# A change to a kernel

A Trainium2 kernel in raw Bass. Each change is traced through the code before it is run; then its result is given, and at the end why.

## The inputs

The reference program's inputs, by name, type and shape:

~~~text
L0_attn_x: float32 [16, 256, 128]
L0_attn_gamma_in: float32 [128]
L0_attn_Wq: float32 [128, 1024]
L0_attn_Wk: float32 [128, 1024]
L0_attn_Wv: float32 [128, 1024]
L0_attn_gnn_w: float32 [2, 64, 64]
L0_attn_gnn_b: float32 [2, 64]
L0_attn_lin_w: float32 [64, 64]
L0_attn_lin_b: float32 [64]
L0_attn_Wo: float32 [1024, 128]
L0_attn_gamma_out: float32 [128]
L0_ffn_norm_weight: float32 [128]
L0_ffn_router_weight: float32 [8, 128]
L0_ffn_gate_up_weight: float32 [8, 704, 128]
L0_ffn_down_weight: float32 [8, 128, 352]
L0_ffn_residual_alpha: float32 []
~~~

## The kernel

This version passes the check below. Parts that the changes do not touch are left out, as marked.

~~~python
import math
from contextlib import ExitStack
import concourse.bass as bass
from concourse import mybir
P = 128
BATCHES, TOKENS, DIM = 16, 256, 128
HEADS, DHEAD = 16, 64
PAIRS = HEADS // 2
DOUBLES = PAIRS // 2
TILES = TOKENS // P
HD = HEADS * DHEAD
ALL = BATCHES * TOKENS
EXPERTS, HID = 8, 352
CHOICES = 2
SIDE = TILES * CHOICES
EARLY = BATCHES - 2
ROOM = BATCHES * TILES
FIRST = EARLY * SIDE - EXPERTS
STEPS = BATCHES * SIDE + EXPERTS - 1
DONE = EARLY * SIDE + EXPERTS - 1
BINS = 2 * EXPERTS
RING = 8
CHUNK = 4
CHUNKS_OUT = BATCHES * TILES // CHUNK
CHUNKS_DONE = EARLY * TILES // CHUNK
ROWS = ALL * CHOICES
ROW = DIM + 2
ID, SHARE = DIM, DIM + 1
CLEAR = 8
PART = 2 * HID // (BATCHES - 2)
WIDE = 2 * HID - (BATCHES - 3) * PART
SLOT_ROWS = (EXPERTS * ROOM + EXPERTS) * P
CHUNKS = [(c, min(P, HID - c)) for c in range(0, HID, P)]
NC = len(CHUNKS)
EPS_LN, EPS_RMS = 1e-5, 1e-6
MASKED = -3.0e38
SCALE = DHEAD ** -0.5
f32, f32r, bf16, u32 = mybir.dt.float32, mybir.dt.float32r, mybir.dt.bfloat16, mybir.dt.uint32
ALU = mybir.AluOpType
ACT = mybir.ActivationFunctionType
X = mybir.AxisListType.X
assert SLOT_ROWS % (CLEAR * P) == 0 and RING % 2 == 0
class Signal:
    def __init__(self, sem, per):
        self.sem, self.per = sem, per
    def wait(self, engine, turn, k):
        if isinstance(turn, int) and turn < 0:
            return
        engine.wait_ge(self.sem, turn * self.per + k)
def build_program(nc, x, wq, wk, wv, wvT, gnn_w, gnn_b, lin_wT, lin_b, wo, gamma_in, gamma_out,
# ... lines 51 to 53 left out
    def sb(name, shape, dt=f32, where=ctx):
        return where.enter_context(nc.sbuf_tensor(name, shape, dt))
    def sem(name):
        return ctx.enter_context(nc.semaphore(name))
    with ctx:
        bank = [ctx.enter_context(nc.psum_tensor(f"bank{i}", [P, 512], f32)) for i in range(8)]
        x_all = sb("x_all", [P, BATCHES * TILES, DIM])
        y_now = sb("y_now", [P, TILES, DIM])
        ident = sb("ident", [P, P])
        half = sb("half", [P, TILES])
        inv_e = sb("inv_e", [P, TILES])
# ... lines 65 to 108 left out
        tiles_all = sb("tiles_all", [P, EXPERTS])
        done = sb("done", [P, EXPERTS])
        last_step = sb("last_step", [P, EXPERTS])
        gap_to = sb("gap_to", [P, EXPERTS])
        passed_by = sb("passed_by", [P, EXPERTS, EXPERTS])
        taken = sb("taken", [P, EXPERTS, ROOM])
        passed = sb("passed", [P, FIRST, EXPERTS])
        upto_bin = sb("upto_bin", [P, BINS, BINS])
        bin_tiles = sb("bin_tiles", [P, BINS])
        bin_start = sb("bin_start", [P, BINS + 1])
        bin_end = sb("bin_end", [P, BINS])
        bin_gap = sb("bin_gap", [P, BINS])
        bin_next = sb("bin_next", [P, BINS])
        step_f = sb("step_f", [P, 2, STEPS])
        step_expert = sb("step_expert", [P, STEPS], u32)
        step_row = sb("step_row", [P, STEPS], u32)
        zin = sb("zin", [P, RING, ROW])
        gu_lo = sb("gu_lo", [P, EXPERTS, 2 * HID], f32r)
        zin_flat = zin[:, :, :].rearrange("p r d -> p (r d)")
        gu_part = zin_flat[:, 0:EXPERTS * WIDE].rearrange("p (e h) -> p e h", e=EXPERTS)
        gu_top = zin_flat[:, EXPERTS * WIDE:2 * EXPERTS * WIDE].bitcast(f32r).rearrange("p (e h) -> p e h", e=EXPERTS)
        zero = gu_lo[:, :, :].rearrange("p e h -> p (e h)")[:, 0:CLEAR * ROW].bitcast(f32)
        def at(name, shape, dt=f32):
            return sb(name, shape, dt, attn)
        raw = at("raw", [P, 3, HD])
        wvt = at("wvt", [P, PAIRS, P])
        linT = at("linT", [P, P])
        maskf = at("maskf", [P, 2, 2, DHEAD], bf16)
        before_f = at("before_f", [P, P])
        w_hi = at("w_hi", [P, 2, HD], f32r)
        w_lo = at("w_lo", [P, 2, HD], f32r)
        v_hi = at("v_hi", [P, HD], f32r)
        v_lo = at("v_lo", [P, HD], f32r)
        vnat = at("vnat", [P, TILES, HD])
        ea = at("ea", [P, 3, 2, P])
        eb = at("eb", [P, 3, 2, 2 * P])
        deg = at("deg", [P, 3, 4, DHEAD])
        qk = at("qk", [P, 2, 2 * TOKENS])
        gt0 = at("gt0", [P, PAIRS, 2, TOKENS])
        gt1 = at("gt1", [P, PAIRS, 2, P])
        gvT = at("gvT", [P, 4, TOKENS])
        vT = at("vT", [P, PAIRS, TOKENS])
        aT = at("aT", [P, PAIRS, TOKENS])
        f1T = at("f1T", [P, 2, 2 * TOKENS])
        g1 = at("g1", [P, 2, 2, TILES, P])
        z1 = at("z1", [P, 2, 2 * TOKENS])
        z2 = at("z2", [P, 2, 2 * TOKENS])
        f2T = at("f2T", [P, 2, 2 * TOKENS])
        wo_sb = at("wo_sb", [P, PAIRS, P])
        gw = at("gw", [P, 2, P])
        gb = at("gb", [P, 2])
        cy_hi = at("cy_hi", [P, P], f32r)
        cy_lo = at("cy_lo", [P, P], f32r)
        lwo = at("lwo", [P, PAIRS, P])
        pick = at("pick", [P, 2, P], bf16)
        mask = at("mask", [P, 2, TILES, DHEAD], bf16)
        idw = at("idw", [P, 2 * P])
        stat = at("stat", [P, TILES, 6])
        mv_ = at("mv_", [P, TILES, 2])
        ve = at("ve", [P, TILES])
        rstd = at("rstd", [P, TILES])
        xh = at("xh", [P, TILES, DIM])
        xt_hi = at("xt_hi", [P, TOKENS], f32r)
        xt_lo = at("xt_lo", [P, TOKENS], f32r)
        nmax = at("nmax", [P, 3, 4])
        ssum = at("ssum", [P, 3, 4])
        den = at("den", [P, 3, 4])
        rs = at("rs", [P, 3, 4])
        wgt = at("wgt", [P, 3, 4])
        attn.close()
        raw_gu = sb("raw_gu", [P, 2, 2 * HID])
        dn = sb("dn", [P, EXPERTS, NC, DIM])
        gu_hi = sb("gu_hi", [P, EXPERTS, 2 * HID], f32r)
# ... lines 182 to 190 left out
        got = sb("got", [P, BATCHES * TILES, CHOICES, DIM])
# ... lines 192 to 211 left out
        d_w = Signal(sem("d_w"), PAIRS)
        p_deg = Signal(sem("p_deg"), PAIRS)
        p_g = Signal(sem("p_g"), PAIRS)
        s_t, a_gt = Signal(sem("s_t"), PAIRS), Signal(sem("a_gt"), PAIRS)
# ... lines 216 to 246 left out
        w_part, a_top, p_low = Signal(sem("w_part"), 16), Signal(sem("a_top"), 1), Signal(sem("p_low"), 1)
        def xt(t):
            return slice(t * P, (t + 1) * P)
        def tokens(b):
            return bass.ds(b * TILES, TILES)
        SMALL_ALL = 12 * 16
        FOLD_ALL = 6 * 16
        POWERS = (3, 9, 13)
        NORMED = 14
        GAP, ONE_HOT = 3, 7
        TABLE_ROWS, TABLE_FIRST, TABLE_REST = 13, 16, 38
        LOGITS, PLACES = TILES * EXPERTS, (SIDE + 1) * EXPERTS
        AUX_Z, AUX_LOGITS, AUX_PLACES = slice(P, 3 * P), slice(3 * P, 3 * P + TILES * EXPERTS), \
            slice(3 * P + TILES * EXPERTS, 3 * P + TILES * EXPERTS + (SIDE + 1) * EXPERTS)
        SCORE_BANKS = ((1, 5), (4, 6), (3, 2), (0, 5), (3, 0), (5, 4), (6, 5), (6, 3))
        QK_AT = ((3, 0), (3, 0), (2, 0), (0, 0), (4, 0), (0, 0), (1, 0), (4, 0))
        GRAPH_AT = (((1, 0), (6, 0)), ((1, 0), (5, 0)), ((2, 0), (3, 0)), ((0, 0), (2, 0)), ((1, 0), (4, 0)), ((6,
            0), (0, 0)), ((0, 0), (6, 0)), ((2, 0), (4, 0)))
        MIX_AT = ((6, 0), (1, 0), (0, 0), (2, 0), (1, 0), (5, 0), (3, 0), (0, 0))
        DEG_AT = ((6, 256), (1, 256), (0, 256), (2, 256), (1, 256), (5, 256), (3, 256), (0, 256))
# ... lines 267 to 269 left out
        VALUES_AT = ((1, 0), (1, 0), (3, 0), (2, 0))
        VALUES_T_AT = ((3, 0), (4, 0), (0, 0), (4, 0))
        X_T_AT, Z_T_AT, Y_NOW_AT, LOGITS_AT, PLACES_AT = (5, 0), (2, 0), (3, 0), (3, 0), (4, 0)
        def score_bank(n, a):
            return bank[SCORE_BANKS[n][a]][:, :]
        TILE_SCORES = (slice(0, P), slice(P, 3 * P))
        def psum(at_, n):
            return bank[at_[0]][:, at_[1]:at_[1] + n]
        def live(j):
            return 0 <= j < STEPS
        def used_before(j, slot):
            return (j - slot + RING - 1) // RING
        BY_PE, BY_DVE, FINAL = (3, 4, 5), (0, 1, 2, 6), CHUNKS_OUT - 1
        AMONG_STEPS = {STEPS - 1: 0, STEPS: 1, STEPS + 1: 2}
        FINAL_PE = slice(FINAL * CHUNK, FINAL * CHUNK + CHUNK // 2)
        FINAL_DVE = slice(FINAL * CHUNK + CHUNK // 2, CHUNKS_OUT * CHUNK)
        def chunk(k):
            return slice(k * CHUNK, (k + 1) * CHUNK)
        block = ctx.enter_context(nc.Block())
        @block.sync
        def _(sp):
# ... lines 291 to 300 left out
            for h in range(2):
                at_ = slice(h * DHEAD, (h + 1) * DHEAD)
                sp.dma_start(linT[at_, at_], lin_wT).then_inc(w_fold, 16)
                sp.dma_start(lb[at_, :], lin_b).then_inc(w_fold, 16)
            for h in range(2):
                at_ = slice(h * DHEAD, (h + 1) * DHEAD)
                for l in range(2):
                    sp.dma_start(gw[at_, l, at_], gnn_w[l]).then_inc(w_small, 16)
                    sp.dma_start(gb[at_, l:l + 1], gnn_b[l:l + 1, :].rearrange("o d -> d o")).then_inc(w_small, 16)
            for dst, src in ((normw[:, :], norm_w), (rtT[:, :], routerT),
                             (gout[:, :], gamma_out.to_broadcast([P, DIM])),
                             (alph[:, :], alpha.to_broadcast([P, 1]))):
                sp.dma_start(dst, src).then_inc(w_small, 16)
            sp.dma_start(x_all[:, 2 * TILES:, :], xv[:, 2 * TILES:, :]).then_inc(w_x, 16)
# ... lines 315 to 326 left out
            def part_load(b):
                sp.dma_start(gu_part, guT[:, :, bass.ds((b - 1) * PART, WIDE)].rearrange("e p h -> p e h")).then_inc(
                    w_part.sem, 16)
# ... lines 330 to 338 left out
            def fetch(k):
                t = slice(k * CHUNK, (k + 1) * CHUNK)
                sp.dma_start(got[:, t, :, :], pv[:, t, :, :]).then_inc(w_got[k], 16)
            def store(t, by, n):
                sp.wait_ge(by, n)
                sp.dma_start(ov[:, t, :], x_all[:, t, :]).then_inc(w_out, 16)
            def all_rows(j):
                for slot in range(RING):
                    sp.wait_ge(w_row[slot], 16 * used_before(j, slot))
            def load(j, row):
                if j >= RING:
                    sp.wait_ge(w_row[j % RING], 16 * (j // RING))
                sp.dma_start(zin[:, j % RING, :], slots[bass.ds(row, P), :]).then_inc(w_zin[j % RING], 16)
# ... lines 352 to 379 left out
        def _(pool):
# ... lines 381 to 383 left out
            nc.gpsimd.memset(linT[:, :], 0.0).then_inc(k_pads, 1)
            nc.gpsimd.memset(ident[:, :], 0.0)
            nc.gpsimd.memset(maskf[:, :, :, :], 0.0)
            nc.gpsimd.memset(pick[:, :, :], 0.0)
            nc.gpsimd.memset(idw[:, :], 0.0).then_inc(k_shape, 1)
            pool.wait_ge(k_shape, 1)
            nc.gpsimd.affine_select(out=ident[:, :], in_=ident[:, :], compare_op=ALU.not_equal, fill=1.0,
                                    base=0, pattern=[[-1, P]], channel_multiplier=1)
            nc.gpsimd.affine_select(out=maskf[:, :, :, :], in_=maskf[:, :, :, :], compare_op=ALU.is_ge, fill=MASKED,
                                    base=0, pattern=[[-DHEAD, 2], [-1, 2], [-1, DHEAD]],
                                    channel_multiplier=1).then_inc(k_ident, 1)
            def more_constants():
                nc.gpsimd.affine_select(out=idw[:, P:2 * P], in_=idw[:, P:2 * P], compare_op=ALU.not_equal, fill=1.0,
                                        base=0, pattern=[[-1, P]], channel_multiplier=1).then_inc(k_idw, 1)
            def low_values():
                pool.wait_ge(k_high, 3)
                for h in range(2):
                    cols = slice(h * 512, (h + 1) * 512)
                    nc.gpsimd.tensor_tensor(v_lo[:, cols], raw[:, 2, cols], v_hi[:, cols].bitcast(f32),
                                            ALU.subtract).then_inc(k_vlow, 1)
            def late_constants():
# ... lines 405 to 407 left out
                nc.gpsimd.memset(before_f[:, :], 1.0)
                nc.gpsimd.memset(upto[:, :, :], 1.0)
                nc.gpsimd.memset(ones_bf[:, :], 1.0)
                nc.gpsimd.memset(eq_bf[:, :, :], 0.0).then_inc(k_shape, 1)
                pool.wait_ge(k_shape, 2)
                nc.gpsimd.memset(bin_next[:, EXPERTS - 1:EXPERTS], 1.0 - EXPERTS)
                nc.gpsimd.memset(bin_next[:, BINS - 1:], 0.0)
                nc.gpsimd.memset(bin_start[:, BINS:], float(EXPERTS * ROOM))
                nc.gpsimd.affine_select(out=upto_bin[:, :, :], in_=upto_bin[:, :, :], compare_op=ALU.is_ge, fill=0.0,
                                        base=0, pattern=[[1, BINS], [-1, BINS]], channel_multiplier=0)
                nc.gpsimd.affine_select(out=before_f[:, :], in_=before_f[:, :], compare_op=ALU.is_gt, fill=0.0,
                                        base=0, pattern=[[1, P]], channel_multiplier=-1)
                nc.gpsimd.affine_select(out=upto[:, :, :], in_=upto[:, :, :], compare_op=ALU.is_ge, fill=0.0,
                                        base=0, pattern=[[1, EXPERTS], [-1, EXPERTS]], channel_multiplier=0)
                nc.gpsimd.iota(zero[:, :].rearrange("p (r d) -> p r d", d=ROW)[:, :, ID].bitcast(u32),
                               pattern=[[1, CLEAR]], base=ROWS, channel_multiplier=CLEAR)
                nc.gpsimd.iota(ids[:, :, :], pattern=[[CHOICES, BATCHES * TILES], [1, CHOICES]], base=0,
                               channel_multiplier=BATCHES * TILES * CHOICES)
                for o, by, base in ((iot, 1, 0), (first_row, ROOM * P, 0), (next_row, ROOM * P, 0), (tile_from, P, 0),
                                    (tile_to, P, P), (step_no, 1, 0)):
                    last = nc.gpsimd.iota(o[:, :], pattern=[[by, o.shape[1]]], base=base, channel_multiplier=0,
                                          allow_small_or_imprecise_dtypes=True)
                last.then_inc(k_consts, 1)
            def deviation(b, step, d_step):
                d_ln.wait(pool, b, d_step)
                nc.gpsimd.tensor_tensor(rstd[:, :], ve[:, :], half[:, 0:TILES], ALU.pow).then_inc(p_ln.sem, 1)
            def graph(b, n):
                s = n % 3
                d_w.wait(pool, b, n + 1)
                nc.gpsimd.tensor_tensor(ea[:, s], ea[:, s],
                                        wgt[:, s, 0:2].unsqueeze(2).to_broadcast([P, 2, P]), ALU.mult)
                nc.gpsimd.tensor_tensor(eb[:, s], eb[:, s],
                                        wgt[:, s, 2:4].unsqueeze(2).to_broadcast([P, 2, 2 * P]),
                                        ALU.mult).then_inc(p_g.sem, 1)
            def degrees(b, n):
                s = n % 3
                nc.gpsimd.tensor_tensor(deg[:, s], den[:, s, :].unsqueeze(2).to_broadcast([P, 4, DHEAD]),
                                        rs[:, s, :].unsqueeze(2).to_broadcast([P, 4, DHEAD]),
                                        ALU.mult).then_inc(p_deg.sem, 1)
            def token_power(p, i):
                d_st.wait(pool, p, POWERS[i])
                nc.gpsimd.tensor_tensor(rs4[:, :], ve4[:, :], half[:, :], ALU.pow).then_inc(p_st.sem, 1)
            def scatter(p, c):
                nc.gpsimd.indirect_dma_start(slots, bass.IndirectOffsetOnAxis(ap=row_now[:, c:c + 1], axis=0),
                                             z4[:, c, :], None).then_inc(z_free.sem, 16)
            def scatters(p):
                d_pl.wait(pool, p, 5)
                nc.gpsimd.tensor_tensor(hold[:, 2:3], half[:, 0:1], half[:, 1:2], ALU.mult)
                for c in range(SIDE):
                    scatter(p, c)
            def rows_out(j):
                d_zout.wait(pool, j, 1)
                nc.gpsimd.indirect_dma_start(
                    pairs, bass.IndirectOffsetOnAxis(ap=zin[:, j % RING, ID:ID + 1].bitcast(u32), axis=0),
                    zout[:, j % RING, :], None, bounds_check=ROWS - 1, oob_is_err=False).then_inc(w_row[j % RING], 16)
            def gate_up_low(b):
                a_top.wait(pool, b, 0)
                nc.gpsimd.tensor_tensor(gu_lo[:, :, bass.ds((b - 1) * PART, WIDE)], gu_part, gu_top.bitcast(f32),
                                        ALU.subtract).then_inc(p_low.sem, 1)
            def shares_ratio(p):
                d_ch.wait(pool, p, GAP)
                nc.gpsimd.tensor_tensor(ratio[:, :], inv_e[:, :], gap[:, :], ALU.pow).then_inc(a_ratio.sem, 1)
            def batch(b, before, routed, after):
                if after is not None:
                    deviation(b + 1, 0, 3)
                if routed is not None:
                    gate_up_low(b - 1)
                graph(b, 0)
                degrees(b, 0)
                graph(b, 1)
                graph(b, 2)
                degrees(b, 1)
                graph(b, 3)
                degrees(b, 2)
                degrees(b, 3)
                graph(b, 4)
                degrees(b, 4)
                graph(b, 5)
                if after is not None:
                    deviation(b + 1, 1, 7)
                degrees(b, 5)
                d_e.wait(pool, b, 7)
                degrees(b, 6)
                graph(b, 6)
                graph(b, 7)
                degrees(b, 7)
                if before is not None:
                    token_power(b - 1, 0)
                if routed is not None:
                    scatters(b - 2)
                if before is not None:
                    token_power(b - 1, 1)
                if routed is not None:
                    z_free.wait(pool, routed, z_free.per)
                if before is not None:
                    token_power(b - 1, 2)
# ... lines 504 to 510 left out
            p_g.wait(pool, 0, PAIRS)
            p_deg.wait(pool, 0, PAIRS)
            p_ln.wait(pool, 1, 2)
            pool.wait_ge(k_low, 2)
# ... lines 515 to 525 left out
            for j in range(STEPS + 2):
# ... lines 527 to 543 left out
                if live(j - 2):
                    rows_out(j - 2)
        @block.tensor
        def _(pe):
            def product(o, st, mo, first, last, **more):
                nc_mm = nc.tensor.matmul
                return nc_mm(o, st, mo, start=first, stop=last, **more)
            def product3(o, st_hi, st_lo, mo_hi, mo_lo, first=True, last=True, **more):
                product(o, st_hi, mo_lo, first, False, **more)
                product(o, st_lo, mo_hi, False, False, **more)
                return product(o, st_hi, mo_hi, False, last, **more)
            def folded_lin(part):
                if part == 0:
                    pe.wait_ge(w_fold, FOLD_ALL)
                else:
                    pe.wait_ge(k_kept, 1)
                for g in range(4 * part, 4 * part + 4):
                    mm = product(bank[7][:, (g % 4) * P:(g % 4 + 1) * P], linT[:, :], wo_sb[:, g, :], True, True)
                mm.then_inc(k_fold, 1)
            def folded_rest():
                pe.wait_ge(k_kept, 2)
                for g in range(PAIRS):
                    product(bank[7][:, 0:P], wvt[:, g, :], wo_sb[:, g, :], g == 0, g == PAIRS - 1)
                for g in range(PAIRS):
                    mm = product(bank[7][:, P:P + 1], wo_sb[:, g, :], lb[:, :], g == 0, g == PAIRS - 1)
                mm.then_inc(k_fold, 1)
            def x_transposed(b):
                d_ln.wait(pe, b, 8)
                for t in range(TILES):
                    mm = nc.tensor.transpose(psum(X_T_AT, TOKENS)[:, xt(t)], xh[:, t, :], ident[:, :])
                mm.then_inc(s_xt.sem, 1)
            def values(b, c):
                t, h = c % 2, c // 2
                if isinstance(b, int) and b == 0 and c == 0:
                    pe.wait_ge(k_vlow, 2)
                cols = slice(h * 512, (h + 1) * 512)
                product3(psum(VALUES_AT[c], 512), xt_hi[:, xt(t)], xt_lo[:, xt(t)],
                         v_hi[:, cols], v_lo[:, cols]).then_inc(s_v.sem, 1)
            def queries_keys(b, n):
                if n == 0:
                    a_xt.wait(pe, b, 1)
                    d_xt.wait(pe, b, 1)
                cols = slice(n * P, (n + 1) * P)
                o = psum(QK_AT[n], 2 * TOKENS)
                product3(o[:, 0:TOKENS], w_hi[:, 0, cols], w_lo[:, 0, cols], xt_hi[:, :], xt_lo[:, :])
                product3(o[:, TOKENS:], w_hi[:, 1, cols], w_lo[:, 1, cols],
                         xt_hi[:, :], xt_lo[:, :]).then_inc(s_qk.sem, 1)
            def scores(b, n):
                a_qk.wait(pe, b, n + 1)
                q, k = qk[:, n % 2, 0:TOKENS], qk[:, n % 2, TOKENS:]
                for h in range(2):
                    for a in range(2):
                        rows = slice(a * DHEAD, (a + 1) * DHEAD)
                        diagonal = score_bank(n, a).rearrange("p (t j) -> p t j", t=TILES)
                        product(diagonal[:, :, h * DHEAD:(h + 1) * DHEAD], pick[rows, h, :],
                                mask[rows, h, :, :], h == 0, False, skip_group_check=True)
                for t in (1, 0):
                    for a in range(2):
                        rows = slice(a * DHEAD, (a + 1) * DHEAD)
                        mm = product(score_bank(n, a)[:, TILE_SCORES[t]], q[rows, xt(t)], k[rows, 0:(t + 1) * P],
                                     False, True, skip_group_check=True)
                mm.then_inc(s_s.sem, 1)
            def values_transposed(b, i):
                a_v.wait(pe, b, 2 * (i // 2) + 2)
                o = psum(VALUES_T_AT[i], 512)
                for m in range(2):
                    n = 2 * i + m
                    for t in range(TILES):
                        mm = nc.tensor.transpose(o[:, m * TOKENS + t * P:m * TOKENS + (t + 1) * P],
                                                 vnat[:, t, n * P:(n + 1) * P], ident[:, :])
                mm.then_inc(s_vt.sem, 1)
            def transposes(b, n):
                s = n % 3
                p_g.wait(pe, b, n + 1)
                left, right = psum(GRAPH_AT[n][0], 2 * TOKENS), psum(GRAPH_AT[n][1], 2 * P)
                for a in range(2):
                    nc.tensor.transpose(left[:, a * TOKENS:a * TOKENS + P], ea[:, s, a, :], ident[:, :])
                    nc.tensor.transpose(left[:, a * TOKENS + P:(a + 1) * TOKENS], eb[:, s, a, 0:P], ident[:, :])
                for a in range(2):
                    mm = nc.tensor.transpose(right[:, a * P:(a + 1) * P], eb[:, s, a, P:], ident[:, :])
                mm.then_inc(s_t.sem, 1)
            def mixed(o, left, n):
                for tile, moving, cols in ((0, gt0, slice(0, TOKENS)), (1, gt1, slice(P, TOKENS))):
                    for a in range(2):
                        rows = slice(a * DHEAD, (a + 1) * DHEAD)
                        mm = product(o[rows, cols], left(tile, a), moving[:, n, a, :], tile == 0,
                                     tile == 1, skip_group_check=True)
                return mm
            def differences(b, n):
                a_gt.wait(pe, b, n + 1)
                mixed(psum(MIX_AT[n], TOKENS), lambda t, a: vnat[:, t, n * P + a * DHEAD:n * P + (a + 1) * DHEAD],
                      n).then_inc(s_d.sem, 1)
            def degrees(b, n):
                p_deg.wait(pe, b, n + 1)
                for t in range(TILES):
                    mm = nc.tensor.transpose(
                        psum(DEG_AT[n], TOKENS)[:, xt(t)],
                        deg[:, n % 3, 2 * t:2 * t + 2, :].rearrange("p a c -> p (a c)"), ident[:, :])
                mm.then_inc(s_deg.sem, 1)
            def output_natural(b, o):
                d_yT.wait(pe, b, 1)
                for t in range(TILES):
                    mm = nc.tensor.transpose(o[:, xt(t)], yT[:, xt(t)], ident[:, :])
                mm.then_inc(s_yn.sem, 1)
            def layer1(b, d):
                if isinstance(b, int) and b == 0 and d == 0:
                    pe.wait_ge(w_small, SMALL_ALL)
                a_d.wait(pe, b, 2 * d + 2)
                o = psum(L1_AT[d], 2 * TOKENS)
                for m in range(2):
                    mm = product(o[:, m * TOKENS:(m + 1) * TOKENS], gw[:, 0, :], gvT[:, 2 * (d % 2) + m, :],
                                 True, True)
                mm.then_inc(s_f1.sem, 1)
            def layer2_in(b, d):
                a_f1.wait(pe, b, d + 1)
                for i in range(2 * TILES):
                    mm = product(psum(L2_IN_AT[d], 512)[:, xt(i)], f1T[:, d % 2, xt(i)], gw[:, 1, :], True, True)
                mm.then_inc(s_g1.sem, 1)
            def layer2(b, d):
                a_g1.wait(pe, b, d + 1)
                for m in range(2):
                    mm = mixed(psum(L2_AT[d], 512)[:, m * TOKENS:(m + 1) * TOKENS],
                               lambda t, a: g1[:, d % 2, m, t, a * DHEAD:(a + 1) * DHEAD], 2 * d + m)
                mm.then_inc(s_h2.sem, 1)
            def output_start(b):
                if isinstance(b, int) and b == 0:
                    pe.wait_ge(k_cy, 2)
                product3(bank[7][:, 0:TOKENS], cy_hi[:, :], cy_lo[:, :], xt_hi[:, :], xt_lo[:, :], last=False)
            def output_graph(b, n):
                a_f2.wait(pe, b, n // 2 + 1)
                product(bank[7][:, 0:TOKENS], lwo[:, n, :],
                        f2T[:, n // 2 % 2, n % 2 * TOKENS:(n % 2 + 1) * TOKENS], False,
                        n == PAIRS - 1).then_inc(s_og.sem, 1)
            def output_attended(b, n):
                d_a.wait(pe, b, n + 1)
                mm = product(bank[7][:, 0:TOKENS], wo_sb[:, n, :], aT[:, n, :], False, False)
            def batch(b, before, routed, after):
                a_v.wait(pe, b, 1)
# ... lines 682 to 818 left out
            def tokens_transposed(p, o):
                d_st.wait(pe, p, NORMED)
                for t in range(TILES):
                    mm = nc.tensor.transpose(o[:, xt(t)], z4[:, t, 0:DIM], ident[:, :])
                mm.then_inc(s_zt.sem, 1)
            def logits(p, o):
                if isinstance(p, int) and p == BATCHES - 1:
                    pe.wait_ge(d_zt, 1)
                else:
                    a_zt.wait(pe, p, 1)
                for t in range(TILES):
                    mm = product(o[:, t * EXPERTS:(t + 1) * EXPERTS], zT[:, xt(t)], rtT[:, :], True, True)
                mm.then_inc(s_lg.sem, 1)
            def places(p, o):
                d_ch.wait(pe, p, ONE_HOT)
                o = o.rearrange("p (c e) -> p c e", e=EXPERTS)
                product(o, before_bf[:, :], eq_bf[:, :, :], True, False, skip_group_check=True)
                for c in range(SIDE):
                    mm = product(o[:, c + 1:, :], ones_bf[:, :],
                                 eq_bf[:, c:c + 1, :].to_broadcast([P, SIDE - c, EXPERTS]), False, c == SIDE - 1,
                                 skip_group_check=True)
                mm.then_inc(s_pre.sem, 1)
            expert_reg = [pe.alloc_register(f"expert{i}") for i in range(4)]
            def load_expert(j):
                pe.load([expert_reg[j % 4]], step_expert[0:1, j:j + 1])
                return pe.snap(expert_reg[j % 4], min_val=0, max_val=EXPERTS - 1)
            def slots_transposed(j):
                pe.wait_ge(w_zin[j % RING], 16 * (j // RING + 1))
                nc.tensor.transpose(bank[4][:, 0:P], zin[:, j % RING, 0:DIM], ident[:, :]).then_inc(s_tz.sem, 1)
            def sorted_gate_up(j, e):
                d_zlo.wait(pe, j, 1)
                if j >= 2:
                    d_hid.wait(pe, j - 2, 1)
                def half_of(w, part):
                    return w[:, bass.ds(e, 1), part * HID:(part + 1) * HID].rearrange("p o h -> p (o h)")
                for part in range(2):
                    mm = product3(bank[2 * part + j % 2][:, 0:HID], sz_hi[:, j % 2, :], sz_lo[:, j % 2, :],
                                  half_of(gu_hi, part), half_of(gu_lo, part))
                    mm.then_inc(s_gu.sem, 1)
            def hidden_transposed(j):
                d_hid.wait(pe, j, 1)
                if j >= 2:
                    a_ht.wait(pe, j - 2, 1)
                for c in range(NC):
                    mm = nc.tensor.transpose(bank[5 + j % 2][:, xt(c)], shid[:, j % 2, xt(c)], ident[:, :])
                mm.then_inc(s_ht.sem, 1)
            def routed(k):
                p, last = BATCHES - 2, BATCHES - 1
                if k == 0:
                    logits(p, bank[7][:, AUX_LOGITS])
                if k == 4:
                    places(p, bank[7][:, AUX_PLACES])
                if k == 19:
                    tokens_transposed(last, bank[7][:, AUX_Z])
                if k == 21:
                    logits(last, bank[7][:, AUX_LOGITS])
                if k == 25:
                    places(last, bank[7][:, AUX_PLACES])
            def sorted_down(j, e):
                a_ht.wait(pe, j, 1)
                if j >= 1:
                    d_zout.wait(pe, j - 1, 1)
                routed(j)
                for c in range(NC):
                    mm = product(bank[7][:, 0:DIM], shT[:, j % 2, c, :],
                                 dn[:, bass.ds(e, 1), c, :].rearrange("p o d -> p (o d)"), c == 0, c == NC - 1)
                mm.then_inc(s_down.sem, 1)
            def output_rest(b):
                output_graph(b, 4)
                output_attended(b, 3)
                output_attended(b, 4)
                output_graph(b, 5)
                output_graph(b, 6)
                output_attended(b, 5)
                output_attended(b, 6)
                output_attended(b, 7)
                output_graph(b, 7)
# ... lines 896 to 941 left out
            def total(t, k, n):
                pe.wait_ge(w_got[k], 16)
                if n >= 4:
                    pe.wait_ge(a_sum, n - 3)
                o = bank[n % 4][:, 0:(t.stop - t.start) * DIM]
                product(o, ident[:, :], got[:, t, 0, :], True, False)
                product(o, ident[:, :], got[:, t, 1, :], False, False)
                product(o, ident[:, :], x_all[:, t, :], False, True).then_inc(s_sum, 1)
            for n, k in enumerate(BY_PE):
                total(chunk(k), k, n)
# ... lines 952 to 954 left out
            def copy(o, i, **more):
                return nc.scalar.activation(o, i, ACT.Copy, **more)
            def high_weights():
                for n, o, scale in ((0, w_hi[:, 0, :], 1.0), (1, w_hi[:, 1, :], SCALE), (2, v_hi[:, :], 1.0)):
                    act.wait_ge(w_raw[n], 16)
                    copy(o, raw[:, n, :], scale=scale).then_inc(k_high, 1)
            def folded_lin(part):
                act.wait_ge(k_fold, part + 1)
                copy(lwo[:, 4 * part:4 * part + 4, :],
                     bank[7][:, :].rearrange("p (g n) -> p g n", g=4)).then_inc(k_kept, 1)
            def x_high(b):
                s_xt.wait(act, b, 1)
                copy(xt_hi[:, :], psum(X_T_AT, TOKENS), scale=gin[:, :]).then_inc(a_xt.sem, 1)
            def values(b, c):
                s_v.wait(act, b, c + 1)
                t, h = c % 2, c // 2
                copy(vnat[:, t, h * 512:(h + 1) * 512], psum(VALUES_AT[c], 512)).then_inc(a_v.sem, 1)
            def queries_keys(b, n):
                s_qk.wait(act, b, n + 1)
                copy(qk[:, n % 2, :], psum(QK_AT[n], 2 * TOKENS)).then_inc(a_qk.sem, 1)
            def exps(b, n, a):
                d_max.wait(act, b, 2 * n + 1 + a)
                s = n % 3
                for t, e in ((0, ea), (1, eb)):
                    i = 2 * t + a
                    done = nc.scalar.activation(e[:, s, a, :], score_bank(n, a)[:, TILE_SCORES[t]], ACT.Exp,
                                                bias=nmax[:, s, i:i + 1], accum_out=ssum[:, s, i:i + 1])
                done.then_inc(a_exp.sem, 1)
            def values_transposed(b, i):
                s_vt.wait(act, b, i + 1)
                copy(vT[:, 2 * i:2 * i + 2, :],
                     psum(VALUES_T_AT[i], 512).rearrange("p (n i) -> p n i", n=2)).then_inc(a_vt.sem, 1)
            def graph(b, n):
                s_t.wait(act, b, n + 1)
                copy(gt0[:, n, :, :], psum(GRAPH_AT[n][0], 2 * TOKENS).rearrange("p (a i) -> p a i", a=2))
                copy(gt1[:, n, :, :],
                     psum(GRAPH_AT[n][1], 2 * P).rearrange("p (a i) -> p a i", a=2)).then_inc(a_gt.sem, 1)
            def mixed_values(b, n):
                d_a.wait(act, b, n + 1)
                copy(gvT[:, n % 4, :], psum(MIX_AT[n], TOKENS)).then_inc(a_d.sem, 1)
            def gelu1(b, d):
                if isinstance(b, int) and b == 0 and d == 0:
                    act.wait_ge(w_small, SMALL_ALL)
                d_z1.wait(act, b, d + 1)
                nc.scalar.activation(f1T[:, d % 2, :], z1[:, d % 2, :], ACT.Gelu,
                                     bias=gb[:, 0:1]).then_inc(a_f1.sem, 1)
            def layer2_in(b, d):
                s_g1.wait(act, b, d + 1)
                copy(g1[:, d % 2, :, :, :],
                     psum(L2_IN_AT[d], 512).rearrange("p (m t d) -> p m t d", m=2, t=TILES)).then_inc(a_g1.sem, 1)
            def gelu2(b, d):
                d_z2.wait(act, b, d + 1)
                nc.scalar.activation(f2T[:, d % 2, :], z2[:, d % 2, :], ACT.Gelu,
                                     bias=gb[:, 1:2]).then_inc(a_f2.sem, 1)
            def gate_up_top(b):
                w_part.wait(act, b, 0)
                copy(gu_top, gu_part).then_inc(a_top.sem, 1)
            def gate_up_high(e):
                act.wait_ge(w_gu[e % 2], 16 * (e // 2 + 1))
                if e == 0:
                    s_qk.wait(act, BATCHES - 1, PAIRS)
                    s_v.wait(act, BATCHES - 1, 4)
                copy(gu_hi[:, e, :], raw_gu[:, e % 2, :]).then_inc(k_gu_hi, 1)
# ... lines 1018 to 1111 left out
            def tokens_transposed(p, o):
                s_zt.wait(act, p, 1)
                copy(zT[:, :], o, scale=normw[:, :]).then_inc(a_zt.sem, 1)
            def shares_ratio(p):
                d_ch.wait(act, p, GAP)
                nc.scalar.activation(ratio[:, :], gap[:, :], ACT.Exp, scale=-1.0).then_inc(a_ratio.sem, 1)
            def slots_high(j):
                s_tz.wait(act, j, 1)
                if j >= 2:
                    s_gu.wait(act, 2 * (j - 2), 2)
                copy(sz_hi[:, j % 2, :], bank[4][:, 0:P], scale=normw[:, :]).then_inc(a_zh.sem, 1)
            def silu(j):
                s_gu.wait(act, 2 * j, 1)
                if j >= 2:
                    d_hid.wait(act, j - 2, 1)
                nc.scalar.activation(ssg[:, j % 2, :], bank[j % 2][:, 0:HID], ACT.Silu).then_inc(a_silu.sem, 1)
            def hidden_transposed(j):
                s_ht.wait(act, j, 1)
                if j >= 2:
                    s_down.wait(act, j - 2, 1)
                copy(shT[:, j % 2, :, :],
                     bank[5 + j % 2][:, 0:NC * P].rearrange("p (c n) -> p c n", c=NC)).then_inc(a_ht.sem, 1)
            def sorted_stage():
                nc.scalar.activation(warm[:, :], half[:, 0:1], ACT.Silu)
                slots_high(0)
                slots_high(1)
                for j in range(STEPS + 1):
                    if live(j):
                        silu(j)
                    if live(j + 2):
                        slots_high(j + 2)
                    if live(j - 1):
                        hidden_transposed(j - 1)
# ... lines 1145 to 1158 left out
            def total(t, n):
                act.wait_ge(s_sum, n + 1)
                copy(x_all[:, t, :], bank[n % 4][:, 0:(t.stop - t.start) * DIM].rearrange(
                    "p (t d) -> p t d", d=DIM)).then_inc(a_sum, 1)
# ... lines 1163 to 1166 left out
        def _(dve):
            V = nc.vector
            def low_weights(n):
                dve.wait_ge(k_high, n + 1)
                V.scalar_tensor_tensor(w_lo[:, n, :], raw[:, n, :], (1.0, SCALE)[n], w_hi[:, n, :].bitcast(f32),
                                       ALU.mult, ALU.subtract).then_inc(k_low, 1)
            def mask_casts(a):
                dve.wait_ge(k_ident, 1)
                rows = slice(a * DHEAD, (a + 1) * DHEAD)
                V.tensor_copy(pick[rows, 0, 0:DHEAD], ident[rows, rows])
                V.tensor_copy(pick[rows, 1, DHEAD - 1:P - 1], ident[rows, rows])
                V.tensor_copy(pick[rows, 1, 0:DHEAD - 1],
                              ident[rows, a * DHEAD:a * DHEAD + 1].to_broadcast([DHEAD, DHEAD - 1]))
                done = V.tensor_copy(mask[rows, :, :, :],
                                 maskf[rows, a, :, :].unsqueeze(2).to_broadcast([DHEAD, 2, TILES, DHEAD]))
                if a == 1:
                    done.then_inc(k_casts, 1)
            def before_cast():
                dve.wait_ge(k_consts, 1)
                V.tensor_copy(before_bf[:, :], before_f[:, :]).then_inc(k_casts, 1)
            def folded_values():
                dve.wait_ge(k_fold, 3)
                V.tensor_copy(yb[:, :], bank[7][:, P:P + 1])
                V.tensor_copy(cy_hi[:, :], bank[7][:, 0:P]).then_inc(k_cy, 1)
                dve.wait_ge(k_cy, 1)
                V.tensor_tensor(cy_lo[:, :], bank[7][:, 0:P], cy_hi[:, :].bitcast(f32),
                                ALU.subtract).then_inc(k_cy, 1)
            def small_weights():
                dve.wait_ge(w_small, SMALL_ALL)
                V.tensor_scalar(alph[:, :], alph[:, :], -0.5, 2.0, ALU.max, ALU.min).then_inc(k_alph, 1)
                dve.wait_ge(k_alph, 1)
            def wait_ahead(signal, turn, k):
                signal.wait(dve, turn, k)
                V.memset(hold[:, 0:1] if signal is d_ln else hold[:, 1:2], 0.0)
            def stats(b, src, step):
                for t in range(TILES):
                    done = V.bn_stats(stat[:, t, :], src(t))
                done.then_inc(d_ln.sem, 1)
            def aggregate(b, step):
                wait_ahead(d_ln, b, step)
                for t in range(TILES):
                    done = V.bn_aggr(mv_[:, t, :], stat[:, t, :])
                done.then_inc(d_ln.sem, 1)
                d_ln.wait(dve, b, step + 1)
                V.tensor_scalar(ve[:, :], mv_[:, :, 1], EPS_LN, None, ALU.add).then_inc(d_ln.sem, 1)
            def normalise(b, step, power, o, src):
                p_ln.wait(dve, b, power)
                for t in range(TILES):
                    done = V.tensor_scalar(o[:, t, :], src(t), mv_[:, t, 0:1], rstd[:, t:t + 1],
                                           ALU.subtract, ALU.mult)
                done.then_inc(d_ln.sem, 1)
            def x_tile(b):
                return lambda t: x_all[:, bass.ds(b * TILES + t, 1), :].rearrange("p o d -> p (o d)")
# ... lines 1220 to 1233 left out
            def x_low(b):
                a_xt.wait(dve, b, 1)
                V.scalar_tensor_tensor(xt_lo[:, :], psum(X_T_AT, TOKENS), gin[:, :],
                                       xt_hi[:, :].bitcast(f32), ALU.mult, ALU.subtract).then_inc(d_xt.sem, 1)
            def maxima(b, n, a):
                s_s.wait(dve, b, n + 1)
                for t in range(TILES):
                    i = 2 * t + a
                    done = V.tensor_reduce(nmax[:, n % 3, i:i + 1], score_bank(n, a)[:, TILE_SCORES[t]], X, ALU.max,
                                           negate=True)
                done.then_inc(d_max.sem, 1)
            def adjacency(b, n):
                s = n % 3
                a_exp.wait(dve, b, 2 * n + 2)
                V.reciprocal(rs[:, s, :], ssum[:, s, :])
                for a in range(2):
                    V.scalar_tensor_tensor(ea[:, s, a, :], ident[:, :], ssum[:, s, a:a + 1], ea[:, s, a, :],
                                           ALU.mult, ALU.max, accum_out=den[:, s, a:a + 1])
                for a in range(2):
                    done = V.scalar_tensor_tensor(eb[:, s, a, :], idw[:, :], ssum[:, s, 2 + a:3 + a],
                                                  eb[:, s, a, :], ALU.mult, ALU.max,
                                                  accum_out=den[:, s, 2 + a:3 + a])
                done.then_inc(d_e.sem, 1)
            def weights(b, n):
                s = n % 3
                d_e.wait(dve, b, n + 1)
                V.reciprocal(wgt[:, s, :], den[:, s, :]).then_inc(d_w.sem, 1)
            def difference(b, n):
                s_d.wait(dve, b, n + 1)
                V.tensor_tensor(aT[:, n, :], psum(MIX_AT[n], TOKENS), vT[:, n, :], ALU.subtract).then_inc(d_d.sem, 1)
            def attended(b, n):
                d_d.wait(dve, b, n + 1)
                V.tensor_tensor(aT[:, n, :], psum(DEG_AT[n], TOKENS), aT[:, n, :], ALU.mult).then_inc(d_a.sem, 1)
            def output_bias(b):
                s_og.wait(dve, b, PAIRS)
                V.tensor_scalar(yT[:, :], bank[7][:, 0:TOKENS], yb[:, :], None, ALU.add).then_inc(d_yT.sem, 1)
            def output_kept(b, o):
                s_yn.wait(dve, b, 1)
                V.tensor_copy(y_now[:, :, :],
                              o.rearrange("p (t d) -> p t d", t=TILES)).then_inc(d_y.sem, 1)
            def layer1_out(b, d):
                s_f1.wait(dve, b, d + 1)
                V.tensor_tensor(z1[:, d % 2, :].rearrange("p (n i) -> p n i", n=2),
                                psum(L1_AT[d], 2 * TOKENS).rearrange("p (n i) -> p n i", n=2), vT[:, 2 * d:2 * d + 2, :],
                                ALU.add).then_inc(d_z1.sem, 1)
            def layer2_out(b, d):
                s_h2.wait(dve, b, d + 1)
                V.tensor_tensor(z2[:, d % 2, :], psum(L2_AT[d], 512), f1T[:, d % 2, :],
                                ALU.add).then_inc(d_z2.sem, 1)
            def batch(b, before, routed, after):
# ... lines 1284 to 1313 left out
                adjacency(b, 2)
                p_deg.wait(dve, b, 1)
                adjacency(b, 3)
                difference(b, 0)
# ... lines 1318 to 1325 left out
                maxima(b, 5, 1)
                p_deg.wait(dve, b, 2)
                adjacency(b, 4)
                if before is not None:
# ... lines 1330 to 1334 left out
                weights(b, 4)
                p_deg.wait(dve, b, 3)
                adjacency(b, 5)
                maxima(b, 6, 1)
# ... lines 1339 to 1414 left out
                def __init__(self, steps, turn, n):
                    self.steps, self.turn, self.n = steps, turn, n
                def done(self, ins):
                    self.n += 1
                    ins.then_inc(self.steps.sem, 1)
                def ready(self):
                    self.steps.wait(dve, self.turn, self.n)
                def ready_ahead(self):
                    wait_ahead(self.steps, self.turn, self.n)
            def norm_tokens(p, step):
                now = tokens(p)
                x1 = x_all[:, now, :]
                def tile(whole, t):
                    return whole[:, bass.ds(p * TILES + t, 1), :].rearrange("p o d -> p (o d)")
                def y(t):
                    return y_now[:, t, :]
                def x(t):
                    return tile(x_all, t)
                def moments(src, s):
                    if s.n:
                        s.ready_ahead()
                    for t in range(TILES):
                        last = V.bn_stats(st4[:, t, :], src(t))
                    s.done(last)
                def variances(s):
                    s.ready_ahead()
                    for t in range(TILES):
                        last = V.bn_aggr(mv4[:, t, :], st4[:, t, :])
                    s.done(last)
                    s.ready()
                    s.done(V.tensor_scalar(ve4[:, :], mv4[:, :, 1], EPS_LN, None, ALU.add))
                def normalised(src, s, power):
                    p_st.wait(dve, p, power)
                    for t in range(TILES):
                        last = V.tensor_scalar(t4[:, t, :], src(t), mv4[:, t, 0:1], rs4[:, t:t + 1],
                                               ALU.subtract, ALU.mult)
                    s.done(last)
# ... lines 1452 to 1459 left out
                elif step == 3:
                    s = Steps(d_st, p, 4)
                    s.ready()
                    s.done(V.tensor_tensor(t4[:, :, :], t4[:, :, :],
                                           gout[:, :].unsqueeze(1).to_broadcast([P, TILES, DIM]), ALU.mult))
                elif step == 4:
                    s = Steps(d_st, p, 5)
# ... lines 1467 to 1488 left out
                elif step == 11:
# ... lines 1490 to 1492 left out
                    for t in range(TILES):
                        V.tensor_scalar(both[:, :, t, 0:DIM],
                                        t4[:, t, :].unsqueeze(1).to_broadcast([P, CHOICES, DIM]),
                                        rs4[:, t:t + 1], None, ALU.mult)
                    for r in range(CHOICES):
# ... lines 1498 to 1500 left out
            def take_logits(p, o):
                s_lg.wait(dve, p, 1)
                Steps(d_ch, p, 0).done(V.tensor_copy(lg[:, :, :], o.rearrange("p (t e) -> p t e", t=TILES)))
            def choose(p, part):
# ... lines 1505 to 1522 left out
                elif part == 'hot':
                    s = Steps(d_ch, p, 5)
                    s.ready()
                    for r in range(CHOICES):
                        last = V.tensor_tensor(eq[:, r, :, :], iot[:, :].unsqueeze(1).to_broadcast([P, TILES, EXPERTS]),
                                               topf[:, :, r:r + 1].to_broadcast([P, TILES, EXPERTS]), ALU.is_equal)
                    s.done(last)
                    s.ready()
# ... lines 1531 to 1533 left out
                    def w(r):
                        return z4[:, r * TILES:(r + 1) * TILES, SHARE]
# ... lines 1536 to 1545 left out
            def take_places(p, o):
                s_pre.wait(dve, p, 1)
                V.tensor_copy(pre_sb[:, :, :], o.rearrange("p (c e) -> p c e", e=EXPERTS)).then_inc(d_pre, 1)
            def place_tokens(p, part):
                if part == 0:
                    dve.wait_ge(d_pre, p + 1)
                    s = Steps(d_pl, p, 0)
                    s.done(V.tensor_tensor(place[:, :, :], pre_sb[:, 0:SIDE, :],
                                           next_row[:, :].unsqueeze(1).to_broadcast([P, SIDE, EXPERTS]), ALU.add))
                    s.ready()
                    s.done(V.tensor_tensor(place[:, :, :], place[:, :, :],
# ... lines 1557 to 1565 left out
            class Table:
                def __init__(self, n):
                    self.n = n
                def then(self, ins):
                    self.n += 1
                    ins.then_inc(d_tab, 1)
                def ready(self):
                    dve.wait_ge(d_tab, self.n)
                def tiles_of(self, o, edge, compare):
                    self.then(V.tensor_tensor(taken[:, :, :], used[:, :].unsqueeze(2).to_broadcast([P, EXPERTS, ROOM]),
                                              edge[:, :].unsqueeze(1).to_broadcast([P, EXPERTS, ROOM]), compare))
                    self.ready()
                    self.then(V.tensor_reduce(o[:, :], taken[:, :, :], X, ALU.add))
                    self.ready()
                def counts(self):
                    self.ready()
                    self.then(V.tensor_tensor(used[:, :], next_row[:, :], first_row[:, :], ALU.subtract))
                    self.ready()
            REST = STEPS - FIRST
            def table_first(i):
# ... lines 1586 to 1591 left out
                if i == 1:
                    t = Table(3)
                    t.ready()
                    t.then(V.tensor_tensor(passed_by[:, :, :], upto[:, :, :],
                                           tiles_full[:, :].unsqueeze(1).to_broadcast([P, EXPERTS, EXPERTS]),
                                           ALU.mult))
                    t.ready()
# ... lines 1599 to 1690 left out
            def slots_low(j):
                a_zh.wait(dve, j, 1)
                V.scalar_tensor_tensor(sz_lo[:, j % 2, :], bank[4][:, 0:P], normw[:, :],
                                       sz_hi[:, j % 2, :].bitcast(f32), ALU.mult, ALU.subtract).then_inc(d_zlo.sem, 1)
            def sorted_hidden(j):
                s_gu.wait(dve, 2 * j, 2)
                a_silu.wait(dve, j, 1)
                if j >= 2:
                    s_ht.wait(dve, j - 2, 1)
                V.tensor_tensor(shid[:, j % 2, 0:HID], bank[2 + j % 2][:, 0:HID], ssg[:, j % 2, :],
                                ALU.mult).then_inc(d_hid.sem, 1)
            def slots_out(j):
                s_down.wait(dve, j, 1)
                if j >= RING:
                    dve.wait_ge(w_row[j % RING], 16 * (j // RING))
                V.tensor_scalar(zout[:, j % RING, :], bank[7][:, 0:DIM], zin[:, j % RING, SHARE:SHARE + 1], None,
                                ALU.mult).then_inc(d_zout.sem, 1)
            def last_transposed(o):
                s_zt.wait(dve, BATCHES - 1, 1)
                V.tensor_scalar(zT[:, :], o, normw[:, :], None, ALU.mult).then_inc(d_zt, 1)
            def taken_from_bank(k):
                p, last = BATCHES - 2, BATCHES - 1
                if k == 0:
                    take_logits(p, bank[7][:, AUX_LOGITS])
                if k == 4:
                    take_places(p, bank[7][:, AUX_PLACES])
                if k == 19:
                    last_transposed(bank[7][:, AUX_Z])
                if k == 21:
                    take_logits(last, bank[7][:, AUX_LOGITS])
                if k == 25:
                    take_places(last, bank[7][:, AUX_PLACES])
# ... lines 1723 to 1736 left out
            def total(t, k, n):
                dve.wait_ge(w_got[k], 16)
                V.tensor_tensor(got[:, t, 0, :], got[:, t, 0, :], got[:, t, 1, :], ALU.add).then_inc(d_part, 1)
                dve.wait_ge(d_part, n + 1)
                V.tensor_tensor(x_all[:, t, :], x_all[:, t, :], got[:, t, 0, :], ALU.add).then_inc(d_sum, 1)
# ... lines 1742 to 1784 left out
def kernel(**inputs):
# ... lines 1786 to 1798 left out
    args = {n: nc.dram_tensor(f"in_{n}", v.shape, f32, kind="ExternalInput").ap() for n, v in given.items()}
    slots = nc.dram_tensor("slots", (SLOT_ROWS, ROW), f32, kind="Internal").ap()
    pairs = nc.dram_tensor("pairs", (ROWS + CLEAR * P, DIM), f32, kind="Internal").ap()
    out = nc.dram_tensor("out", (ALL, DIM), f32, kind="ExternalOutput").ap()
# ... lines 1803 to 1806 left out
~~~

## The check

Each version is built for the chip and then run in the instruction-level simulator with its race detector on. The run must end, and the outputs must be finite and agree with the reference within bounds. A version can fail by a data race, a semaphore race, a deadlock, NaN or inf, wrong values, a read of memory that it has not written, or a refusal by the build. The simulator fills memory that was never written with NaN and refuses most reads of bytes that still belong to an earlier tile.

## Change 1, to the kernel above

~~~diff
--- before.py
+++ after.py
@@ -142,7 +142,7 @@
         vnat = at("vnat", [P, TILES, HD])
         ea = at("ea", [P, 3, 2, P])
         eb = at("eb", [P, 3, 2, 2 * P])
-        deg = at("deg", [P, 3, 4, DHEAD])
+        deg = at("deg", [P, 3, 4])
         qk = at("qk", [P, 2, 2 * TOKENS])
         gt0 = at("gt0", [P, PAIRS, 2, TOKENS])
         gt1 = at("gt1", [P, PAIRS, 2, P])
@@ -441,9 +441,7 @@
                                         ALU.mult).then_inc(p_g.sem, 1)
             def degrees(b, n):
                 s = n % 3
-                nc.gpsimd.tensor_tensor(deg[:, s], den[:, s, :].unsqueeze(2).to_broadcast([P, 4, DHEAD]),
-                                        rs[:, s, :].unsqueeze(2).to_broadcast([P, 4, DHEAD]),
-                                        ALU.mult).then_inc(p_deg.sem, 1)
+                nc.gpsimd.tensor_tensor(deg[:, s, :], den[:, s, :], rs[:, s, :], ALU.mult).then_inc(p_deg.sem, 1)
             def token_power(p, i):
                 d_st.wait(pool, p, POWERS[i])
                 nc.gpsimd.tensor_tensor(rs4[:, :], ve4[:, :], half[:, :], ALU.pow).then_inc(p_st.sem, 1)
@@ -638,7 +636,7 @@
                 for t in range(TILES):
                     mm = nc.tensor.transpose(
                         psum(DEG_AT[n], TOKENS)[:, xt(t)],
-                        deg[:, n % 3, 2 * t:2 * t + 2, :].rearrange("p a c -> p (a c)"), ident[:, :])
+                        deg[:, n % 3, 2 * t:2 * t + 2].unsqueeze(2).to_broadcast([P, 2, DHEAD]), ident[:, :])
                 mm.then_inc(s_deg.sem, 1)
             def output_natural(b, o):
                 d_yT.wait(pe, b, 1)
~~~

### Trace

1. The hunks, in order.
 - Hunk 1: `deg` goes from `[P, 3, 4, DHEAD]` to `[P, 3, 4]` in the `attn` region, 3072 bytes per partition to 48.
 - Hunk 2: the Pool `degrees` writes four products per partition from `den` and `rs`. `p_deg` still rises by 1.
 - Hunk 3: the PE `degrees` transposes `deg[:, n % 3, 2*t:2*t+2]`, broadcast to `[P, 2, DHEAD]`, into `DEG_AT[n]`. `s_deg` is untouched.

2. Values. Before, `deg[p, s, i, c] = den[p, s, i] * rs[p, s, i]` for all 64 c. Index i is `2 * t + a`, as in `maxima`, `exps` and `adjacency`. For n=0, t=0 the new operand gives i=0 for 64 columns and i=1 for 64. For t=1 it gives i=2 and 3. For n=4, slot 1, and n=7, slot 1, the columns are the same. After transposition, row a*64+c of the bank holds the product for head a. `attended` multiplies `aT` rows in that same layout. The fp32 product is bit-identical, so no value changes.

3. Does the Pool write cover all that PE reads? It writes `deg[:, s, :]`, four floats. PE reads floats 0:2 for t=0 and 2:4 for t=1 of the same slot, after `p_deg.wait(pe, b, n + 1)`. The increment sits on the producing instruction, and for GPSIMD that fires once all eight cores' writes have landed. Nothing unwritten is read.

4. Inputs of the Pool product. `graph(b, n)` waits `d_w` at n+1. `weights` waits `d_e` at n+1 before issuing the reciprocal that raises `d_w`, so `den` and `rs` are complete. The one early case, `degrees(b, 6)` ahead of `graph(b, 6)`, has `d_e.wait(pool, b, 7)` in front. The next writer of the slot, `adjacency(b, 3)`, still follows `p_deg.wait(dve, b, 1)`; pairs 4 and 5 follow 2 and 3 likewise. No wait or increment was removed.

5. Reuse of a `deg` slot. Pool writes slot 0 for n=0, 3, 6; PE reads n=0 before n=3 is written? For n=6: `d_e` at 7 needs `a_exp`, which needs `d_max`, which needs `s_s` at 7 from PE's `scores(6)`. Matmuls complete in program order, so earlier PE reads are done if `degrees(3)` is issued before `scores(6)`. The PE `batch` order is left out, but the change leaves the order of accesses to each slot as it was. Each slot is still a disjoint range, now 16 bytes, so slots do not begin to overlap.

6. Moved addresses. `attn.close()` lets later buffers reuse the region, so shrinking `deg` slides everything after it down by about 3 KiB. Could `gu_hi`, guarded only by `s_qk` and `s_v`, now hit something else?
 - Sizes from the region start: `raw` to 12288, `wvt` 16384, `linT` 16896, `maskf` 17408, `before_f` 17920, `w_hi` 26112, `w_lo` 34304, `v_hi` 38400, `v_lo` 42496, `vnat` 50688, `ea` 53760, `eb` 59904, then `deg`.
 - Overlay: `raw_gu` to 5632, `dn` 17920, `gu_hi` 40448.
 All three end inside `v_lo`, well before `deg`, so what they cover is unchanged.

7. The buffers of the unprinted lines 182 to 190 start at 40448, and `got` (32768 bytes) follows. `got` may land over `qk`, `gt0` and `gt1`, whose placement shifts. Its loads are the `fetch` calls for pair rows, which the expert steps produce, and those consume routed tokens after attention. The exact waits are left out, and the printed code shows no early write there.

8. Is the Pool instruction legal? Both inputs and output are SBUF fp32 `[P, 4]`, with partitions from dim 0. PSUM is not touched.

9. Is the PE operand legal? Dim 0 remains the partition with its full step; the later dims have steps 1 and 0, counts 2 and 64, 128 columns. The pattern is an ordinary step/count list, with alignment to 4 bytes. Fast weight load does not apply to fp32. A zero-step broadcast already feeds PE as a moving operand in `places`; here it enters a transpose as `in_`. Other printed transposes pass 2-D inputs, and this one passes three dims against a 2-D `[P, P]` output slice. The Trainium skill does not say whether the builder compares ranks. The element counts agree, 128 by 128. This remains an open risk of refusal.

10. PSUM side: output dtype fp32, bank `DEG_AT[n]`, columns 256:512, same writes and same `s_deg`. A repeated source element changes nothing about bank conflicts.

11. Weighing. Values, coverage, semaphores and overlays close. The riskiest new access is the step-0 three-dim input of `nc.tensor.transpose`; its data is closed by `p_deg.wait(pe, b, n + 1)`, and only its acceptance by the builder is unproved. The forecast is a pass, with refusal by the build as the main alternative.

Verdict before the run: it passes the check (chance of passing: 77 in 100).

### Result

The version was refused by the build.

~~~text
AssertionError: matmul: the stationary operand (lhsT) lowers to [[12, 128], [1, 2], [0, 64]], which must be a [K, M] pattern with exactly one free dimension (got 3 dims including the partition dim); slice or rearrange lhsT so its free dims merge (the compiler back end: "RHS AP can only have one free dimension")
  line 544, in build_program: @block.tensor
  line 933, in _: batch(0, None, None, 1)
  line 715, in batch: degrees(b, 0)
  line 637, in degrees: mm = nc.tensor.transpose(
~~~

## Trying a fix

The message refuses the stationary operand of the PE `degrees` transpose: `[[12, 128], [1, 2], [0, 64]]` has two free dimensions, and one is allowed. `deg` is now `[P, 3, 4]`, so a partition row is 12 floats; the slice gives step 1, count 2, and `to_broadcast([P, 2, DHEAD])` adds step 0, count 64. Steps 1 and 0 cannot merge, while the old contiguous 128 floats did. Hunk 3 set this off; step 9 feared a rank comparison and took the pattern itself as legal. The repair must present one free dimension per stationary operand. One transpose per head does so, with pattern `[[12, 128], [0, 64]]` and output rows `a * DHEAD` onward. Restoring the wide `deg` would undo the change. The broadcast in `places` is a moving operand and may stay.

~~~diff
--- before.py
+++ after.py
@@ -635,7 +635,8 @@
                 p_deg.wait(pe, b, n + 1)
                 for t in range(TILES):
-                    mm = nc.tensor.transpose(
-                        psum(DEG_AT[n], TOKENS)[:, xt(t)],
-                        deg[:, n % 3, 2 * t:2 * t + 2].unsqueeze(2).to_broadcast([P, 2, DHEAD]), ident[:, :])
+                    for a in range(2):
+                        mm = nc.tensor.transpose(
+                            psum(DEG_AT[n], TOKENS)[a * DHEAD:(a + 1) * DHEAD, xt(t)],
+                            deg[:, n % 3, 2 * t + a:2 * t + a + 1].to_broadcast([P, DHEAD]), ident[:, :])
                 mm.then_inc(s_deg.sem, 1)
             def output_natural(b, o):
~~~

Each operand now has one free dimension of 64 columns. The four outputs cover both 64-row halves and both token tiles, and `s_deg` still rises once, on the last transpose. `mixed` already writes 64-row outputs at partition 64 from 128-row operands. The remaining risk is a refusal of step 0 in a stationary operand or of a 64-column transpose, or a fault hidden behind this one, such as moved buffers. A pass is likelier. Chance of passing: 80 in 100.

The patched version was refused by the build.

~~~text
DOES NOT COMPILE: (Matmult: I-1527)Source Kernel "kernel:"File "kernel.py",line 638 [INTERNAL_ERROR] [NCC_IBIR151] PSUM partition on transpose matrix multiplication outputs must be 0, got partition 64 instead!
[cut]
~~~

### A second try, on top of the first

The first fault is gone: the stationary operand with one free dimension was accepted, and the build now refuses the output of the patched transposes. With fp32 operands, as here, a transpose output must start at partition 0, and the message reports partition 64. In the first patch, a = 1 gives rows `a * DHEAD:(a + 1) * DHEAD`, that is 64 to 127, so the first patch caused this one. Head a=1 still has to reach rows 64 to 127, where `attended` multiplies it with `aT`, so the rows cannot move. An ordinary matmul with `ident` as moving operand computes the same `deg.T @ ident`, and `mixed` already writes rows 64 to 127 that way through `product`. Each output is its own group, with start and stop both True. No other printed transpose writes from partition 64. The message is cut.

~~~diff
--- before.py
+++ after.py
@@ -636,7 +636,7 @@
                 for t in range(TILES):
                     for a in range(2):
-                        mm = nc.tensor.transpose(
+                        mm = product(
                             psum(DEG_AT[n], TOKENS)[a * DHEAD:(a + 1) * DHEAD, xt(t)],
-                            deg[:, n % 3, 2 * t + a:2 * t + a + 1].to_broadcast([P, DHEAD]), ident[:, :])
+                            deg[:, n % 3, 2 * t + a:2 * t + a + 1].to_broadcast([P, DHEAD]), ident[:, :], True, True)
                 mm.then_inc(s_deg.sem, 1)
             def output_natural(b, o):
~~~

An ordinary matmul may start its output at partition 64, as `mixed` shows, and each row of the product sums one value times 1.0 with zeros, so the values should hold. Its start flag clears only bits, and `differences` finishes its group without these products in between. Remaining risks are the step of 0 in the stationary operand, an objection to groups sharing the bank, and faults that the refusal hid in left-out lines. A pass is likelier. Chance of passing: 82 in 100.

The patched version passed the check.

The run confirms that an ordinary matmul takes a stationary operand of step 0 and may write from partition 64; the patched version was not run on a chip. The patch cures the fault and keeps the small `deg` and the four Pool products. It gives up transpose mode, and PE issues four matmuls per pair in place of two transposes. No other printed place needs the mend. The `product` form was not tried on the old wide `deg`.

## Why change 1 failed

Both rules come from the messages. A transpose is built as a matmul with its input stationary, and a stationary operand may have exactly one free dimension. With fp32 operands, as here, the PSUM output in transpose mode must also start at partition 0; an ordinary matmul's need not. Before the change, `rearrange("p a c -> p (a c)")` merged the two dims, because 64 = 1 × 64, and each transpose wrote all 128 rows.

On a chip. The build refuses this version, so no program exists and nothing reaches a chip.

The trace in hindsight. Step 9 went wrong. It held that "The pattern is an ordinary step/count list" and looked for the risk in a rank comparison between input and output. It likened the operand to the broadcast in `places`, but there the stationary operand is `ones_bf[:, :]`, which is flat. It never asked which matmul role `in_` takes or whether steps 1 and 0 merge. The printed code pointed there: the removed line merged its dims, and every printed stationary operand has one free dim. Step 11 inherited the error.

The first try repeated a part of this: it took `mixed`, an ordinary matmul, as evidence for where a transpose may write. The second run refused that, and the patched version uses `product`, the form that `mixed` does support.

Step 5 reasons partly from an unprinted PE order. Its closing point carries it for the change as made: the order of accesses to each slot stays as it was. The sizes in step 6 recount correctly, but its "All three end inside `v_lo`" is false: only `gu_hi` ends there, while `raw_gu` ends inside `raw` and `dn` at the end of `before_f`. All three still end before `deg`, so what they cover is unchanged.

To carry over. When a change puts a broadcast or extra dim on a matmul's stationary operand or a transpose's input, write out its [step, count] list and check that the free dims merge into one. A multi-dim moving operand elsewhere does not show that the stationary side accepts it, and a matmul that writes from partition 64 does not show that a transpose may.
